# A change to a kernel

A Trainium2 kernel in raw Bass. Each change is traced through the code before it is run; then its result is given, and at the end why.

## The inputs

From the reference program:

~~~python
kernel_name = 'mk_gnn_preln_d2_gnn_r8_460af6'
~~~

The reference program's inputs, by name, type and shape:

~~~text
x: float32 [1250, 512]
src: int32 [21250]
dst: int32 [21250]
node_vec1: float32 [1250, 1]
L0_gnn_f_w1: float32 [64, 16]
L0_gnn_f_b1: float32 [16]
L0_gnn_f_w2: float32 [16, 16]
L0_gnn_f_b2: float32 [16]
L0_gnn_s1_w: float32 [4, 16, 512]
L0_gnn_s1_b: float32 [4, 512]
L0_gnn_b1_w: float32 [4, 16, 512]
L0_gnn_b1_b: float32 [4, 512]
L0_gnn_wq: float32 [4, 512, 512]
L0_gnn_bq: float32 [4, 512]
L0_gnn_wk: float32 [4, 512, 512]
L0_gnn_bk: float32 [4, 512]
L0_gnn_wv: float32 [4, 512, 512]
L0_gnn_bv: float32 [4, 512]
L0_gnn_wo: float32 [4, 512, 512]
L0_gnn_bo: float32 [4, 512]
L0_gnn_s2_w: float32 [4, 16, 512]
L0_gnn_s2_b: float32 [4, 512]
L0_gnn_b2_w: float32 [4, 16, 512]
L0_gnn_b2_b: float32 [4, 512]
L0_gnn_m_w1: float32 [4, 512, 512]
L0_gnn_m_b1: float32 [4, 512]
L0_gnn_m_w2: float32 [4, 512, 512]
L0_gnn_m_b2: float32 [4, 512]
L1_gnn_W1: float32 [512, 512]
L1_gnn_b1: float32 [512]
L1_gnn_W2: float32 [512, 512]
L1_gnn_b2: float32 [512]
~~~

## The kernel

This version passes the check below. Parts that the changes do not touch are left out, as marked.

~~~python
from contextlib import ExitStack
import concourse.bass as bass
from concourse import mybir
ALU = mybir.AluOpType
ACT = mybir.ActivationFunctionType
F32 = mybir.dt.float32
F32R = mybir.dt.float32r
F16 = mybir.dt.float16
BF16 = mybir.dt.bfloat16
I32 = mybir.dt.int32
AX_X = mybir.AxisListType.X
N = 1250
D = 512
E = 21250
L = 4
H = 4
DH = D // H
C = 16
NFREQ = 32
T = 125
NT = N // T
W = 2 * T
NC = NT // 2
KD = D // 128
EC = E // T
TRIO = 3
ECP = EC + TRIO
KC = 96
UNITS = 2 * H
PROJECTED = [1, 2, 3, 4, 0]
EPS = 1e-5
SCALE = DH ** -0.5
LN_AT = 1e-19
BIG = 1e38
FLOOR = 1e30
MAGIC = 1.5 * 2.0 ** 23
COLS = [(0, 512), (512, 1024), (1024, N)]
PIECES = [(0, 4), (4, 8), (8, NT)]
AHEAD = 2
AHEAD_OF = "sb y yT yTp zC v_e ct ct_t ct_e ttr Te zB k_e Tp q_st qg wa vt".split()
LOW_ROWS = 112
def build(nc, x, src, dst, node_vec1, f_w1, f_b1, f_w2, f_b2, s1_w, s1_b, b1_w, b1_b, wq, bq, wk, bk, wv, bv,
          wo, bo, s2_w, s2_b, b2_w, b2_b, m_w1, m_b1, m_w2, m_b2, g_W1, g_b1, g_W2, g_b2, out):
    counts_dram = nc.dram_tensor("counts_scratch", [N, N], F32, kind="Internal").ap()
    q_dram = nc.dram_tensor("q_scratch", [NC, 128, KD * W], F32, kind="Internal").ap()
    bias_dram = nc.dram_tensor("edge_bias_scratch", [N, N], F32, kind="Internal").ap()
    with ExitStack() as ctx:
        at = [(nc.sbuf_base + 31) // 32 * 32]
        def place(name, shape, dt, where):
            return nc.alloc_sbuf_tensor_at(name, shape, dt, offset=where)
        def region(nbytes):
            start = at[0]
            at[0] += (nbytes + 31) // 32 * 32
            assert at[0] <= nc.sbuf_usable_end, at[0]
            return start
        def sb(name, shape, dt=F32):
            n = 1
            for k in shape[1:]:
                n *= k
            return place(name, shape, dt, region(n * (2 if dt in (F16, BF16) else 4)))
        def sem(name):
            return ctx.enter_context(nc.semaphore(name))
# ... lines 63 to 65 left out
        V = place("V", [T, 2, NT, D], F32R, r_kv + 2 * 4 * KD * N)
        pbuf = sb("pbuf", [T, 2 * N])
        P = pbuf[:, :].rearrange("p (b n) -> p b n", b=2)
# ... lines 69 to 71 left out
        PT = place("PT", [T, 2, 2, NT, W], F32R, r_pt)
        wa = place("wa", [128, 3, 2, KD, D], F32R, r_pt)
        WV, WK, WQ = (wa[:, i] for i in range(3))
# ... lines 75 to 78 left out
        WO = wm[:, 0]
        WOS = place("WOS", [128, 2, KD, D], F32R, r_wm)
# ... lines 81 to 124 left out
        def packer(start, end):
            cur = [start]
            def pack(name, shape, dt=F32):
                here = cur[0]
                n = 1
                for k in shape[1:]:
                    n *= k
                cur[0] += (n * (2 if dt in (F16, BF16) else 4) + 31) // 32 * 32
                assert cur[0] <= end + 31, (name, cur[0] - start)
                return place(name, shape, dt, here)
            return pack
# ... lines 136 to 192 left out
        ps = ctx.enter_context(nc.psum_tensor("ps", [128, 8, 512], F32))
        psf = ps[:, :, :].rearrange("p b n -> p (b n)")
        ACC = (0, 1536)
# ... lines 196 to 200 left out
        CONSTS = 16
        EARLY_CONSTS = 8
# ... lines 203 to 213 left out
        def rows(ap2):
            return ((0, LOW_ROWS), (LOW_ROWS, T))
        def settled(eng):
            eng.sem_inc(s["settled"], 1)
        @block.sync
        def _(sp):
            def move(to, of, name):
                for a, b in ((0, LOW_ROWS), (LOW_ROWS, T)):
                    sp.dma_start(to[a:b], of[a:b]).then_inc(s[name], 16)
# ... lines 223 to 236 left out
            def load_w(slot, w, name):
                sp.dma_start(slot, w.rearrange("(k p) n -> p k n", p=128)).then_inc(s[name], 16)
            def lay(w, l):
                return w[bass.ds(l, 1)].rearrange("a k n -> (a k) n") if not isinstance(l, int) else w[l]
            def row(b, l):
                return b[bass.ds(l, 1), :] if not isinstance(l, int) else b[l:l + 1, :]
            def load_attn(l, to):
                load_w(to[:, 0], lay(wv, l), "ldA")
                load_w(to[:, 1], lay(wk, l), "ldA")
                load_w(to[:, 2], lay(wq, l), "ldA")
                sp.dma_start(bvb[:, :], row(bv, l).to_broadcast([T, D])).then_inc(s["ldA"], 16)
            def load_ln(l, sw, sbias, bw, bbias):
                for q in (0, 32, 64):
                    sp.dma_start(lnw[q:q + C, 0, :], lay(sw, l)).then_inc(s["ldLN"], 16)
                    sp.dma_start(lnw[q + C:q + C + 1, 0, :], row(sbias, l)).then_inc(s["ldLN"], 16)
                    sp.dma_start(lnw[q:q + C, 1, :], lay(bw, l)).then_inc(s["ldLN"], 16)
                    sp.dma_start(lnw[q + C:q + C + 1, 1, :], row(bbias, l)).then_inc(s["ldLN"], 16)
            def load_o(l):
                load_w(WO, lay(wo, l), "ldO")
            def load_m(l):
                load_w(wm[:, 2], lay(m_w1, l), "ldM")
            def load_output_biases(l):
                sp.wait_ge(s["v_mm"], 2 * NC * (l + 1))
                sp.dma_start(bob[:, :], row(bo, l).to_broadcast([T, D])).then_inc(s["ldB"], 16)
                sp.dma_start(b2b[:, :], row(m_b2, l).to_broadcast([T, D])).then_inc(s["ldB"], 16)
            def load_bias(g, u):
                for a, b in ((0, LOW_ROWS), (LOW_ROWS, T)):
                    start = g * W + u * T + a
                    view = bias_dram[bass.ds(start, b - a), :] if not isinstance(g, int) else bias_dram[start:start + b - a, :]
                    sp.dma_start(bt[a:b, u, :], view).then_inc(s[f"st{u}"], 16)
            def q_view(c):
                return q_dram[c] if isinstance(c, int) else q_dram[bass.ds(c, 1)].rearrange("a p n -> (a p) n")
# ... lines 269 to 278 left out
            def load_counts(i):
                move(c_rows[i % 2], counts_dram[i * T:(i + 1) * T, :], f"c_ld{i % 2}")
            def bias_row(i):
                sp.wait_ge(s["bdone"], i + 1)
                move(bias_dram[i * T:(i + 1) * T, :], b_rows[i % 2], f"bst_out{i % 2}")
                if i + 2 < NT:
                    load_counts(i + 2)
# ... lines 286 to 288 left out
            def load_x(tiles):
                for i in tiles:
                    move(xs[:, i, :] if i < 8 else ztmp[:, i - 8, :], x[i * T:(i + 1) * T, :], "g_x")
            def layer(l, last, first=False):
# ... lines 293 to 318 left out
                with sp.Fori(0, NC - 1) as g:
                    G = l * NC + g
# ... lines 321 to 364 left out
        def _(pool):
# ... lines 366 to 419 left out
            def split_ln(i):
                pool.wait_ge(s["ldLN"], 192 * (i + 1))
                pool.wait_ge(s["sb"], AHEAD + NC * i)
                settled(pool)
                g.tensor_copy(lnS[:, :, :], lnw[:, :, :]).then_inc(s["lnhi"], 1)
                pool.wait_ge(s["lnhi"], i + 1)
                settled(pool)
                q = slice(32, 32 + C + 1)
                g.tensor_tensor(lnS[q, :, :], lnw[q, :, :], lnS[q, :, :].bitcast(F32), ALU.subtract).then_inc(s["lnS"], 1)
                pool.wait_ge(s["lnS"], i + 1)
                settled(pool)
            def cond_chunk(f, c):
                pool.wait_ge(s["sb"], AHEAD + f)
                settled(pool)
                g.tensor_copy(condc[:, :], condS[:, bass.ds(c * W, W)].bitcast(F32)).then_inc(s["condc"], 1)
# ... lines 435 to 437 left out
            def q_head(l, g_, h):
                G = l * NC + g_
                if isinstance(g_, int) and g_ == 0:
                    pool.wait_ge(s["q_e"], KD * NC * l + KD * (NC - 1) + h + 1)
                else:
                    pool.wait_ge(s["q_ld"], 16 * ((NC - 1) * l + g_))
                settled(pool)
                g.tensor_copy(qg[:, 0, h, :], qc[:, h, :]).then_inc(s["qgh"], 1)
                pool.wait_ge(s["qgh"], H * G + h + 1)
                settled(pool)
                g.tensor_tensor(qg[:, 1, h, :], qc[:, h, :], qg[:, 0, h, :].bitcast(F32), ALU.subtract).then_inc(s["qg"], 1)
            def v_split(l, n, us=range(2)):
                for u in us:
                    i = 2 * (l * NC + n) + u
                    pool.wait_ge(s["vt"], AHEAD + i + 1)
                    settled(pool)
                    vh, vl = (V[:, a, 2 * PROJECTED[n] + u, :] for a in range(2))
                    g.tensor_copy(vh, ztmp[:, u, :]).then_inc(s["vhi"], 1)
                    pool.wait_ge(s["vhi"], i + 1)
                    g.tensor_tensor(vl, ztmp[:, u, :], vh.bitcast(F32), ALU.subtract).then_inc(s["v_e"], 1)
            def attn_bias(l, g_):
                pool.wait_ge(s["ldB"], 32 * (l + 1))
                pool.wait_ge(s["xn"], 2 * NC * l + NC)
                settled(pool)
                for u in range(2):
                    i = 2 * g_ + u
                    z_i = z[:, i, :] if isinstance(i, int) else z[:, bass.ds(i, 1), :].rearrange("p a d -> p (a d)")
                    g.tensor_tensor(z_i, z_i, bob[:, :], ALU.add).then_inc(s["zb"], 1)
# ... lines 466 to 476 left out
            def mlp_bias(l, c):
                pool.wait_ge(s["ldB"], 32 * (l + 1))
                pool.wait_ge(s["xn"], 2 * NC * l + NC + c + 1)
                settled(pool)
                for i in (2 * c, 2 * c + 1):
                    g.tensor_tensor(z[:, i, :], z[:, i, :], b2b[:, :], ALU.add).then_inc(s["zm"], 1)
            def add_x(c):
                pool.wait_ge(s["g_x"], 32 * NT)
                pool.wait_ge(s["zC"], AHEAD + 2 * NC * (L - 1) + 2 * (c + 1))
                settled(pool)
                for i in (2 * c, 2 * c + 1):
                    g.tensor_tensor(z[:, i, :], z[:, i, :], xs[:, i, :] if i < 8 else ztmp[:, i - 8, :], ALU.add).then_inc(s["zx"], 1)
            def h_low(l, c, js):
                for j in js:
                    pool.wait_ge(s["hraw"], KD * (l * NC + c) + j + 1)
                    settled(pool)
                    g.tensor_tensor(hT[:, 1, j, :], qc[:, j, :], hT[:, 0, j, :].bitcast(F32), ALU.subtract).then_inc(s["h_e"], 1)
            def layer(l, last):
# ... lines 495 to 501 left out
                with pool.Fori(0, NC - 1) as g_:
                    G = l * NC + g_
# ... lines 504 to 512 left out
                for c in range(NC):
                    h_low(l, c, (0, 1))
                    if c + 2 < NC:
                        cond_chunk(2 * NC * l + NC + c + 2, c + 2)
                    elif c + 2 == NC and not last:
                        split_ln(2 * l + 2)
                        cond_chunk(2 * NC * (l + 1), PROJECTED[0])
                    h_low(l, c, (2, 3))
                    if c + 1 < NC:
                        mlp_bias(l, c + 1)
                    if last and c > 0:
                        add_x(c - 1)
                    if c == 1:
                        pool.wait_ge(s["wmS"], 2 * l + 2)
                    if 0 < c < 4 and not (last and c > 1):
                        split_wa(wa_raw, l + 1, c - 1, 0 if last else 3 - c, 32 if last else 64, KD)
            for i in range(2):
                pool.wait_ge(s[f"cnt_out{i}"], NT * 16)
            with pool.Fori(0, L - 1) as l:
                layer(l, False)
            layer(L - 1, True)
            add_x(NC - 1)
            g.memset(ones[:, :], 1.0).then_inc(s["onesr"], 1)
        @block.scalar
        def _(act):
            sc = nc.scalar
            act.wait_ge(s["emb_f"], 1)
            sc.activation(embT[:, :], phr[:, :], ACT.Sin, scale=6.2831850).then_inc(s["emb"], 1)
            act.wait_ge(s["consts"], CONSTS)
            act.wait_ge(s["emb_h"], 3)
            act.wait_ge(s["small_ld"], 16 * 5)
            sc.activation(h1T[:, :], psf[0:C, ACC[1]:ACC[1] + N], ACT.Silu, bias=fb[:, 0:1]).then_inc(s["h1"], 1)
            sc.preload_act_table_set("natural_log_exp_and_others")
            act.wait_ge(s["cond_mm"], 3)
            for a, b in COLS:
                sc.activation(condT[0:C, a:b], psf[0:C, ACC[1] + a:ACC[1] + b], ACT.Identity, bias=fb[:, 1:2]).then_inc(s["condT"], 1)
            def count_out(t):
                act.wait_ge(s["ct_mm"], t + 1)
                if t >= 2:
                    act.wait_ge(s["ct_t"], AHEAD + 3 * (t - 1))
                sc.activation(ct[t % 2], psf[0:T, ACC[t % 2]:ACC[t % 2] + N], ACT.Copy, accum_out=deg[:, t:t + 1]).then_inc(s["ct"], 1)
            def blocks_out(t):
                if t >= 2:
                    act.wait_ge(s[f"cnt_out{t % 2}"], 32 * (t // 2))
                for p, (a, b) in enumerate(PIECES):
                    act.wait_ge(s["ct_t"], AHEAD + (t * 3 + p + 1))
                    sc.activation(cblk[t % 2][:, a:b, :], ps_q[0:T, p % 2, 0:(b - a) * T].rearrange("p (t n) -> p t n", n=T),
                                  ACT.Copy).then_inc(s["ct_e"], 1)
            def bias_halves(i):
                act.wait_ge(s[f"c_ld{i % 2}"], 32 * (i // 2 + 1))
                if i >= 2:
                    act.wait_ge(s[f"bst_out{i % 2}"], 32 * (i // 2))
                sc.activation(b_rows[i % 2][:, :], c_rows[i % 2][:, :], ACT.Ln, bias=ln_at[:, :]).then_inc(s["bln"], 1)
                act.wait_ge(s["bln"], i + 1)
                sc.activation(c_rows[i % 2][:, :], c_rows[i % 2][:, :], ACT.Relu, bias=big[:, :], scale=-BIG).then_inc(s["bmask"], 1)
            def split_wa_hi():
                act.wait_ge(s["ldA"], 64)
                for i in (2, 1, 0):
                    sc.activation(wa[:, i, 0], wm[:, i], ACT.Copy).then_inc(s["wa_hi"], 1)
            def node_relu():
                act.wait_ge(s["i_st"], 2)
                sc.activation(dis_a[:, :], mv_all[:, :, 1], ACT.Ln, bias=eps[:, :]).then_inc(s["i_st"], 1)
                act.wait_ge(s["i_st"], 3)
                sc.activation(dis0[:, :], dis_a[:, :], ACT.Exp, scale=-0.5).then_inc(s["i_st"], 1)
                act.wait_ge(s["i_st"], 9)
                for t in range(NT):
                    sc.activation(z[:, t, :], z[:, t, :], ACT.Relu, bias=dis_b[:, t:t + 1], scale=dis[:, t:t + 1]).then_inc(s["z0"], 1)
            count_out(0)
            node_relu()
            split_wa_hi()
            for t in range(1, NT):
                count_out(t)
                blocks_out(t - 1)
            def rsqrt0(f):
                act.wait_ge(s["stats"], f + 1)
                sc.activation(lnv[:, :], mv[:, :, 1], ACT.Ln, bias=eps[:, :]).then_inc(s["lnv"], 1)
                act.wait_ge(s["lnv"], f + 1)
                sc.activation(r0[:, :], lnv[:, :], ACT.Exp, scale=-0.5).then_inc(s["r0"], 1)
            def front_relu(c):
                f = 2 * NC * L + c
                act.wait_ge(s["g_nb"], c + 1)
                act.wait_ge(s["yTp"], AHEAD + 2 * f - 2)
                for u in range(2):
                    e = sc.activation((xn if c % 2 else y)[:, u, :], z[:, 2 * c + u, :], ACT.Relu, bias=nt_a[:, u:u + 1], scale=rstd[:, u:u + 1])
                e.then_inc(s["y"], 1)
            def yT_out(f, yT=yT):
                for a in range(2):
                    act.wait_ge(s["yTp"], AHEAD + 2 * f + a + 1)
                    sc.activation(yT[:, 0, 2 * a:2 * a + 2].rearrange("p k n -> p (k n)"), ps_yT[:, a, 0:2 * W],
                                  ACT.Copy).then_inc(s["yThi"], 1)
            def q_out(l, n):
                act.wait_ge(s["q_st"], AHEAD + 16 * (l * (NC - 1) + n))
                act.wait_ge(s["qg"], AHEAD + H * NC * l)
                for j in range(KD):
                    if j % 2 == 0:
                        act.wait_ge(s["q_mm"], KD * (l * NC + n) + j + 2)
                        settled(act)
                    sc.activation(qc[:, j, :], ps_q[:, j // 2, (j % 2) * W:(j % 2 + 1) * W], ACT.Identity,
                                  bias=cols[:, bass.ds(l * KD + j, 1)], scale=SCALE).then_inc(s["q_e"], 1)
            def k_out(l, n):
                c = PROJECTED[n]
                for j in range(KD):
                    if j % 2 == 0:
                        act.wait_ge(s["k_mm"], KD * (l * NC + n) + j + 2)
                        settled(act)
                    sc.activation(kT[:, 0, j, c * W:(c + 1) * W], ps_yT[:, j // 2, (j % 2) * W:(j % 2 + 1) * W], ACT.Identity,
                                  bias=cols[:, bass.ds(l * KD + (L * KD + j), 1)]).then_inc(s["khi"], 1)
            def h_out(l, c):
                for j in range(KD):
                    act.wait_ge(s["h_mm"], KD * (l * NC + c) + (j | 1) + 1)
                    for o, name in ((hT[:, 0, j, :], "hhi"), (qc[:, j, :], "hraw")):
                        sc.activation(o, ps_q[:, j // 2, (j % 2) * W:(j % 2 + 1) * W], ACT.Relu,
                                      bias=cols[:, bass.ds(2 * L * KD + l * KD + j, 1)]).then_inc(s[name], 1)
            def split_m(l):
                act.wait_ge(s["ldM"], 16 * (l + 1))
                act.wait_ge(s["PV"], H * NC * (l + 1))
                sc.activation(wmS[:, 0, 0], wm[:, 2], ACT.Copy).then_inc(s["wm_hi"], 1)
                act.wait_ge(s["ldM2"], 16 * (l + 1))
                sc.activation(wmS[:, 1, 0], m2r[:, :, :], ACT.Copy).then_inc(s["wm_hi"], 1)
            def exp_unit(U, u):
                act.wait_ge(s["ttr"], AHEAD + U + 1)
                if u is not None:
                    sc.activation(P[:, u, :], P[:, u, :], ACT.Exp, bias=nmx[:, u:u + 1], scale=-1.0,
                                  accum_out=den[:, u:u + 1]).then_inc(s["exp"], 1)
            def turn_out(U, h, u):
                for i, (a, b) in enumerate(PIECES):
                    act.wait_ge(s["Tp"], AHEAD + 3 * U + i + 1)
                    sc.activation(PT[:, h % 2, 0, a:b, u * T:(u + 1) * T],
                                  ps_T[0:T, i, 0:(b - a) * T].rearrange("p (t n) -> p t n", n=T), ACT.Copy).then_inc(s["Thi"], 1)
            def attn_out(G, h):
                act.wait_ge(s["PV"], H * G + h + 1)
                sc.activation(outTg[:, h, :], ps_q[:, h % 2, 0:W], ACT.Copy).then_inc(s["oTh"], 1)
            def unit(G, k, last):
                turn_out(UNITS * G + k, k // 2, k % 2)
                if k + 2 < UNITS or not last:
                    exp_unit(UNITS * G + k + 2, k % 2)
            def attn_first(G, before):
                unit(G, 0, False)
                if before:
                    attn_out(G - 1, H - 1)
                unit(G, 1, False)
            def attn_rest(G, last, norm=None):
                for k in range(2, UNITS):
                    unit(G, k, last)
                    if k % 2:
                        attn_out(G, k // 2 - 1)
                    if last and k == UNITS - 1:
                        rsqrt0(norm)
            def degrees():
                act.wait_ge(s["g_dg"], 1)
                sc.activation(dis_a[:, :], dis_b[:, :], ACT.Ln).then_inc(s["g_dg"], 1)
                act.wait_ge(s["g_dg"], 2)
                sc.activation(dis0[:, :], dis_a[:, :], ACT.Exp, scale=-0.5).then_inc(s["g_dg"], 1)
            def layer(l, last, first=False):
                f = 2 * NC * l
                act.wait_ge(s["zm"], 2 * NC * l)
                for n in range(NC - 1):
                    yT_out(f + n, yT if n % 2 else yTb)
                    rsqrt0(f + n + 1)
                    q_out(l, n)
                    k_out(l, n)
                    if first:
                        for i in (2 * n, 2 * n + 1):
                            bias_halves(i)
                yT_out(f + NC - 1, yTb)
                q_out(l, NC - 1)
                k_out(l, NC - 1)
                if first:
                    for i in (NT - 2, NT - 1):
                        bias_halves(i)
                if last:
                    degrees()
                exp_unit(UNITS * NC * l, 0)
                exp_unit(UNITS * NC * l + 1, 1)
                attn_first(l * NC, False)
                with act.Fori(0, NC - 1) as g_:
                    attn_rest(l * NC + g_, False)
                    attn_first(l * NC + g_ + 1, True)
                f2 = 2 * NC * l + NC
                attn_rest(l * NC + NC - 1, True, f2)
                attn_out(l * NC + NC - 1, H - 1)
                split_m(l)
                if last:
                    for c in range(NC):
                        yT_out(f2 + c)
                        rsqrt0(f2 + c + 1)
                        if c == NC - 1:
                            front_relu(0)
                        h_out(l, c)
                    rsqrt0(f2 + NC + 1)
                    front_relu(1)
                else:
                    with act.Fori(0, NC) as c:
                        yT_out(f2 + c)
                        rsqrt0(f2 + c + 1)
                        h_out(l, c)
            rsqrt0(0)
            blocks_out(NT - 1)
            layer(0, False, True)
            with act.Fori(1, L - 1) as l:
                layer(l, False)
            layer(L - 1, True)
            fg = 2 * NC * L
            yT_out(fg)
            for c in range(NC):
                if c + 1 < NC:
                    yT_out(fg + c + 1, yT2 if c % 2 == 0 else yT)
                if c + 2 < NC:
                    rsqrt0(fg + c + 2)
                    front_relu(c + 2)
                for u in range(2):
                    act.wait_ge(s["g_hs_mm"], 2 * c + u + 1)
                    sc.activation(hs[:, 2 * c + u, :], ps_q[0:T, u, :], ACT.Copy, scale=dis[:, 2 * c + u:2 * c + u + 1]).then_inc(s["g_hs"], 1)
            for j in range(KD):
                for p, (a, b) in enumerate(COLS):
                    act.wait_ge(s["g_agd"], 3 * j + p + 1)
                    sc.activation(aggT[:, j, a:b], aggT[:, j, a:b], ACT.Relu,
                                  bias=cols[:, 3 * L * KD + j:3 * L * KD + j + 1]).then_inc(s["g_agT"], 1)
        @block.vector
        def _(dve):
            v = nc.vector
            dve.wait_ge(s["edge_ld"], 16 * 4)
            for i, r in ((0, 128), (1, EC - 128), (2, 128), (3, EC - 128)):
                e = v.tensor_copy(edge_f[0:r, i, :], edge_i[0:r, i, :])
            e.then_inc(s["edge_f"], 1)
            dve.wait_ge(s["consts"], EARLY_CONSTS)
            v.tensor_copy(low[:, :], low_i[:, :]).then_inc(s["prefix"], 1)
            v.tensor_scalar(freq[:, :], freq_i[:, :], 1.0 / 16, None, ALU.mult).then_inc(s["prefix"], 1)
            v.tensor_copy(iota16[:, :], iota_i[:, :]).then_inc(s["prefix"], 1)
            dve.wait_ge(s["prefix"], 2)
            dve.wait_ge(s["edge_f"], 1)
            for hf, r in ((0, 128), (1, EC - 128)):
                v.tensor_reduce(mm_[0:r, hf, 0:1], edge_f[0:r, 2 + hf, :], AX_X, ALU.max)
                v.tensor_reduce(mm_[0:r, hf, 1:2], edge_f[0:r, 2 + hf, :], AX_X, ALU.min)
                v.tensor_scalar(mm_[0:r, hf, 4:5], low[0:r, NT:NT + 1], -1.0, float(ECP - 128 * hf), ALU.mult, ALU.add)
                e = v.tensor_scalar(mm_[0:r, hf, 5:6], low[0:r, NT:NT + 1], float(1 + 128 * hf), None, ALU.add)
            e.then_inc(s["rm"], 1)
            dve.wait_ge(s["rm"], 1)
            for hf, r in ((0, 128), (1, EC - 128)):
                v.tensor_scalar(mm_[0:r, hf, 2:3], mm_[0:r, hf, 1:2], float(-T), None, ALU.add)
                e = v.tensor_scalar(rel[0:r, hf, NT:2 * NT], low[0:r, 0:NT], mm_[0:r, hf, 0:1], None, ALU.is_le)
            e.then_inc(s["rel"], 1)
            dve.wait_ge(s["rel"], 1)
            for hf, r in ((0, 128), (1, EC - 128)):
                e = v.scalar_tensor_tensor(out=rel[0:r, hf, 0:NT], in0=low[0:r, 0:NT], scalar=mm_[0:r, hf, 2:3],
                                           in1=rel[0:r, hf, NT:2 * NT], op0=ALU.is_gt, op1=ALU.mult)
            e.then_inc(s["rel"], 1)
            dve.wait_ge(s["rel"], 2)
            for hf, r in ((0, 128), (1, EC - 128)):
                v.tensor_scalar(cand[0:r, hf, 0:NT], rel[0:r, hf, 0:NT], mm_[0:r, hf, 4:5], None, ALU.mult)
                e = v.tensor_scalar(cand[0:r, hf, NT:2 * NT], rel[0:r, hf, 0:NT], mm_[0:r, hf, 5:6], None, ALU.mult)
            e.then_inc(s["cand"], 1)
            dve.wait_ge(s["edge_t"], 1)
            v.tensor_copy(edgeT[:, :, 0:EC], ps[0:T, 7, 0:2 * EC].rearrange("p (a e) -> p a e", a=2)).then_inc(s["edgeT"], 1)
            dve.wait_ge(s["cand_t"], 1)
            v.tensor_reduce(red[:, :], ps[0:2 * NT, 5, 0:EC], AX_X, ALU.max).then_inc(s["red"], 1)
            dve.wait_ge(s["red_t"], 1)
            n_tab = [0]
            def tab_step(ins):
                n_tab[0] += 1
                ins.then_inc(s["tab"], 1)
                dve.wait_ge(s["tab"], n_tab[0])
            R = [rtab[:, i * NT:(i + 1) * NT] for i in range(6)]
            tab_step(v.tensor_copy(rtab[:, 0:2 * NT], ps[0:1, 5, 256:256 + 2 * NT]))
            tab_step(v.tensor_tensor(R[3], R[0], R[1], ALU.add))
            tab_step(v.tensor_scalar(R[4], R[3], float(-ECP), 1.0, ALU.add, ALU.max))
            tab_step(v.tensor_scalar(R[2], R[0], -1.0, float(ECP), ALU.mult, ALU.add))
            tab_step(v.tensor_scalar(tab[:, 0:NT], R[2], float(ECP - TRIO), None, ALU.min))
            tab_step(v.tensor_scalar(R[1], R[4], 1.0 / TRIO, 1.0 / TRIO, ALU.mult, ALU.add))
            tab_step(v.tensor_scalar(R[5], R[1], MAGIC, -MAGIC, ALU.add, ALU.add))
            tab_step(v.tensor_copy(tab[:, NT:2 * NT], R[5]))
            tab_step(v.memset(rtab[:, 0:2], 0.0))
            for t in range(2, NT, 2):
                tab_step(v.tensor_tensor(rtab[:, t:t + 2], rtab[:, t - 2:t], R[5][:, t - 2:t], ALU.add))
            v.tensor_copy(tab[:, 2 * NT:3 * NT], R[0]).then_inc(s["tabi"], 1)
            dve.wait_ge(s["tabi"], 1)
            dve.wait_ge(s["edgeT"], 1)
            dve.wait_ge(s["prefix"], 3)
            def one_hots(t):
                ring = t % 2
                first = dve.value_load(tab[0:1, t:t + 1], min_val=0, max_val=ECP - TRIO)
                trios = dve.value_load(tab[0:1, NT + t:NT + t + 1], min_val=1, max_val=EC // TRIO + 1)
                before = dve.value_load(tab[0:1, 2 * NT + t:2 * NT + t + 1], min_val=0, max_val=(EC // TRIO + 1) * NT)
                with dve.Fori(0, trios) as i:
                    used = dve.snap((before + i) * TRIO)
                    chunk0 = dve.snap((first + i * TRIO).with_bounds(min_val=0, max_val=ECP - TRIO))
                    for b in range(TRIO):
                        slot = ring * TRIO + b
                        dve.wait_ge(s[f"oh_used{ring}"], used + (b + 1))
                        v.tensor_scalar(oh_dst[:, slot, 0:T], iota16[:, t * T:(t + 1) * T],
                                        edgeT[:, 1, bass.ds(chunk0 + b, 1)], None, ALU.is_equal)
                        v.tensor_scalar(oh_src[:, slot, :], iota16[:, :], edgeT[:, 0, bass.ds(chunk0 + b, 1)], None,
                                        ALU.is_equal).then_inc(s[f"onehot{ring}"], 1)
            def embed():
                dve.wait_ge(s["small_ld"], 16 * 5)
                v.tensor_scalar(ph[:, :], nb[:, :], freq[:, 0:1], offs[:, 0:1], ALU.mult, ALU.add).then_inc(s["emb_u"], 1)
                dve.wait_ge(s["emb_u"], 1)
                v.tensor_scalar(phr[:, :], ph[:, :], MAGIC, -MAGIC, ALU.add, ALU.add).then_inc(s["emb_r"], 1)
                dve.wait_ge(s["emb_r"], 1)
                v.tensor_tensor(phr[:, :], ph[:, :], phr[:, :], ALU.subtract).then_inc(s["emb_f"], 1)
            def columns():
                dve.wait_ge(s["brow_t"], 1)
                v.tensor_scalar(cols[:, 0:L * KD], ps[:, 6, 0:L * KD], SCALE, None, ALU.mult)
                v.tensor_copy(cols[:, L * KD:], ps[:, 6, L * KD:3 * L * KD + KD]).then_inc(s["cols"], 1)
            def node_stats():
                dve.wait_ge(s["x_ld"], 32 * NT)
                for t in range(NT):
                    e = v.bn_stats(stats_all[:, t, :], z[:, t, :])
                e.then_inc(s["i_st"], 1)
                dve.wait_ge(s["i_st"], 1)
                for t in range(NT):
                    e = v.bn_aggr(mv_all[:, t, :], stats_all[:, t, :])
                e.then_inc(s["i_st"], 1)
                dve.wait_ge(s["i_st"], 4)
                v.scalar_tensor_tensor(out=dis_a[:, :], in0=mv_all[:, :, 1], scalar=EPS, in1=dis0[:, :], op0=ALU.add,
                                       op1=ALU.mult).then_inc(s["i_st"], 1)
                dve.wait_ge(s["i_st"], 5)
# ... lines 830 to 837 left out
            def split_wa_lo(i):
                dve.wait_ge(s["wa_hi"], 3 - i)
                v.tensor_tensor(wa[:, i, 1], wm[:, i], wa[:, i, 0].bitcast(F32), ALU.subtract).then_inc(s["wa"], 1)
            def edge_bias(i):
                dve.wait_ge(s["bln"], i + 1)
                dve.wait_ge(s["bmask"], i + 1)
                v.tensor_tensor(b_rows[i % 2][:, :], b_rows[i % 2][:, :], c_rows[i % 2][:, :], ALU.subtract).then_inc(s["bdone"], 1)
            def cond_split():
                dve.wait_ge(s["consts"], CONSTS)
                dve.wait_ge(s["condT"], 3)
                v.tensor_copy(condS[0:C + 1, :], condT[:, :])
                v.tensor_copy(condS[32:32 + C + 1, :], condT[:, :]).then_inc(s["condS0"], 1)
                dve.wait_ge(s["condS0"], 1)
                v.tensor_tensor(condS[64:64 + C + 1, :], condT[:, :], condS[0:C + 1, :].bitcast(F32), ALU.subtract).then_inc(s["condS"], 1)
# ... lines 852 to 862 left out
            def front_stats(f, c):
                for u in range(2):
                    e = v.bn_stats(stats[:, u, :], tile_of(c, u))
                e.then_inc(s["bn"], 1)
                dve.wait_ge(s["bn"], f + 1)
                settled(dve)
                for u in range(2):
                    e = v.bn_aggr(mv[:, u, :], stats[:, u, :])
                e.then_inc(s["stats"], 1)
            def tile_of(c, u):
                i = 2 * c + u
                return z[:, i, :] if isinstance(i, int) else z[:, bass.ds(i, 1), :].rearrange("p a d -> p (a d)")
            def front_norm(f, c):
                front_rstd(f)
                for u in range(2):
                    e = v.tensor_scalar(xn[:, u, :], tile_of(c, u), mv[:, u, 0:1], rstd[:, u:u + 1], ALU.subtract, ALU.mult)
                e.then_inc(s["xn"], 1)
            def front_rstd(f):
                dve.wait_ge(s["r0"], f + 1)
                dve.wait_ge(s["stats"], f + 1)
                v.scalar_tensor_tensor(out=nt_a[:, :], in0=mv[:, :, 1], scalar=EPS, in1=r0[:, :], op0=ALU.add,
                                       op1=ALU.mult).then_inc(s["nw"], 1)
                dve.wait_ge(s["nw"], 4 * f + 1)
                v.tensor_tensor(nt_b[:, :], nt_a[:, :], r0[:, :], ALU.mult).then_inc(s["nw"], 1)
                dve.wait_ge(s["nw"], 4 * f + 2)
                v.tensor_scalar(nt_c[:, :], nt_b[:, :], -0.5, 1.5, ALU.mult, ALU.add).then_inc(s["nw"], 1)
                dve.wait_ge(s["nw"], 4 * f + 3)
                v.tensor_tensor(rstd[:, :], nt_c[:, :], r0[:, :], ALU.mult).then_inc(s["nw"], 1)
                dve.wait_ge(s["nw"], 4 * f + 4)
            def front_mod(f):
                dve.wait_ge(s["sb"], AHEAD + f + 1)
                dve.wait_ge(s["xn"], f + 1)
                dve.wait_ge(s["yTp"], AHEAD + 2 * f)
                for u in range(2):
                    e = v.scalar_tensor_tensor(out=y[:, u, :], in0=ps_sb[:, u, 0, :], scalar=1.0, in1=xn[:, u, :],
                                               op0=ALU.add, op1=ALU.mult)
                e.then_inc(s["ysc"], 1)
                dve.wait_ge(s["ysc"], f + 1)
                for u in range(2):
                    e = v.tensor_tensor(y[:, u, :], y[:, u, :], ps_sb[:, u, 1, :], ALU.add)
                e.then_inc(s["y"], 1)
            def yT_low(f, yT=yT):
                for a in range(2):
                    dve.wait_ge(s["yThi"], 2 * f + a + 1)
                    v.tensor_tensor(yT[:, 1, 2 * a:2 * a + 2].rearrange("p k n -> p (k n)"), ps_yT[:, a, 0:2 * W],
                                    yT[:, 0, 2 * a:2 * a + 2].bitcast(F32).rearrange("p k n -> p (k n)"),
                                    ALU.subtract).then_inc(s["yT"], 1)
            def split_m(l, i):
                dve.wait_ge(s["wm_hi"], 2 * l + i + 1)
                v.tensor_tensor(wmS[:, i, 1], m2r[:, :, :] if i else wm[:, 2], wmS[:, i, 0].bitcast(F32), ALU.subtract).then_inc(s["wmS"], 1)
            def k_out(l, n):
                c = PROJECTED[n]
                for j in range(KD):
                    if j % 2 == 0:
                        dve.wait_ge(s["khi"], KD * (l * NC + n) + j + 2)
                        settled(dve)
                    v.scalar_tensor_tensor(out=kT[:, 1, j, c * W:(c + 1) * W], in0=ps_yT[:, j // 2, (j % 2) * W:(j % 2 + 1) * W],
                                           scalar=cols[:, bass.ds(l * KD + (L * KD + j), 1)],
                                           in1=kT[:, 0, j, c * W:(c + 1) * W].bitcast(F32), op0=ALU.add,
                                           op1=ALU.subtract).then_inc(s["k_e"], 1)
            def v_out(l, n, u):
                dve.wait_ge(s["ldA"], 64 * (l + 1))
                dve.wait_ge(s["v_mm"], 2 * (l * NC + n) + u + 1)
                dve.wait_ge(s["v_e"], AHEAD + 2 * (l * NC + n) - 1 + u)
                v.tensor_tensor(ztmp[:, u, :], ps_q[0:T, u, :], bvb[:, :], ALU.add).then_inc(s["vt"], 1)
            def score_max(G, U, u, first):
                dve.wait_ge(s["S"], U + 1)
                dve.wait_ge(s[f"st{u}"], 32 * (G + 1))
                if not first:
                    dve.wait_ge(s["Tp"], AHEAD + (3 * (U - 1)))
                settled(dve)
                v.tensor_tensor_reduce(out=P[:, u, :], in0=ps_S, in1=bt[:, u, :], scale=-1.0, scalar=FLOOR,
                                       op0=ALU.add, op1=ALU.min, accum_out=nmx[:, u:u + 1]).then_inc(s["ttr"], 1)
            def normalise(U, u):
                dve.wait_ge(s["exp"], U + 1)
                v.tensor_scalar(dmx[:, u:u + 1], den[:, u:u + 1], 1e-30, None, ALU.max).then_inc(s["dmx"], 1)
                dve.wait_ge(s["dmx"], U + 1)
                v.reciprocal(rden[:, u:u + 1], dmx[:, u:u + 1]).then_inc(s["rden"], 1)
                dve.wait_ge(s["rden"], U + 1)
                v.tensor_scalar(P[:, u, :], P[:, u, :], rden[:, u:u + 1], None, ALU.mult).then_inc(s["P"], 1)
            def turn_low(U, h, u):
                for i, (a, b) in enumerate(PIECES):
                    dve.wait_ge(s["Thi"], 3 * U + i + 1)
                    o = PT[:, h % 2, :, a:b, u * T:(u + 1) * T]
                    v.tensor_tensor(o[:, 1], ps_T[0:T, i, 0:(b - a) * T].rearrange("p (t n) -> p t n", n=T),
                                    o[:, 0].bitcast(F32), ALU.subtract).then_inc(s["Te"], 1)
            def out_low(G, h):
                dve.wait_ge(s["oTh"], H * G + h + 1)
                v.tensor_tensor(outTl[:, h, :], ps_q[:, h % 2, 0:W], outTg[:, h, :].bitcast(F32), ALU.subtract).then_inc(s["oT"], 1)
            def attn_add(l, g_):
                G = l * NC + g_
                for u in range(2):
                    dve.wait_ge(s["zb"], 2 * G + u + 1)
                    dve.wait_ge(s["wo_mm"], 2 * G + u + 1)
                    v.tensor_tensor(tile_of(g_, u), ps_q[0:T, u, :], tile_of(g_, u), ALU.add).then_inc(s["zB"], 1)
            def mlp_add(l, c, yT=yT):
                a = l * NC + c
                for u in range(2):
                    dve.wait_ge(s["zm"], 2 * a + u + 1)
                    dve.wait_ge(s["o_mm"], 2 * a + u + 1)
                    v.tensor_tensor(tile_of(c, u), ps_q[0:T, u, :], tile_of(c, u), ALU.add).then_inc(s["zC"], 1)
                    if u == 0:
                        yT_low(2 * NC * l + NC + c + 1, yT)
            def unit(G, k, last):
                n = k + 2
                if n < UNITS or not last:
                    score_max(G + n // UNITS, UNITS * G + n, n % 2, False)
                turn_low(UNITS * G + k, k // 2, k % 2)
                if n < UNITS or not last:
                    normalise(UNITS * G + n, n % 2)
            def attn_first(l, g_, before):
                for k in range(2):
                    unit(l * NC + g_, k, False)
                    if before and k == 0:
                        out_low(l * NC + g_ - 1, H - 1)
                if before:
                    attn_add(l, g_ - 1)
            def attn_rest(l, g_, last):
                for k in range(2, UNITS):
                    unit(l * NC + g_, k, last)
                    if k % 2:
                        out_low(l * NC + g_, k // 2 - 1)
            def front_relu(c):
                f = 2 * NC * L + c
                dve.wait_ge(s["zx"], 2 * (c + 1))
                front_stats(f, c)
                front_rstd(f)
                v.scalar_tensor_tensor(out=nt_a[:, :], in0=mv[:, :, 0], scalar=-1.0, in1=rstd[:, :], op0=ALU.mult,
                                       op1=ALU.mult).then_inc(s["g_nb"], 1)
            def degrees():
                v.tensor_scalar(dis_b[:, :], deg[:, :], 1.0, None, ALU.add).then_inc(s["g_dg"], 1)
                dve.wait_ge(s["g_dg"], 3)
                v.tensor_tensor(dis_a[:, :], dis_b[:, :], dis0[:, :], ALU.mult).then_inc(s["g_dg"], 1)
                dve.wait_ge(s["g_dg"], 4)
                v.tensor_tensor(dis_a[:, :], dis_a[:, :], dis0[:, :], ALU.mult).then_inc(s["g_dg"], 1)
                dve.wait_ge(s["g_dg"], 5)
                v.tensor_scalar(dis_b[:, :], dis_a[:, :], -0.5, 1.5, ALU.mult, ALU.add).then_inc(s["g_dg"], 1)
                dve.wait_ge(s["g_dg"], 6)
                v.tensor_tensor(dis[:, :], dis_b[:, :], dis0[:, :], ALU.mult).then_inc(s["g_dg"], 1)
                dve.wait_ge(s["g_dg"], 7)
            def project(l, n):
                f, c = 2 * NC * l + n + 1, PROJECTED[n + 1]
                front_stats(f, c)
                front_norm(f, c)
                front_mod(f)
                k_out(l, n)
                v_out(l, n, 0)
                yT_low(f, yTb if n % 2 else yT)
                v_out(l, n, 1)
            def layer(l, last, first=False):
                f = 2 * NC * l
                dve.wait_ge(s["zC"], AHEAD + f)
                settled(dve)
                for n in range(NC - 1):
                    project(l, n)
                    if first:
                        for i in (2 * n, 2 * n + 1):
                            edge_bias(i)
                k_out(l, NC - 1)
                if last:
                    degrees()
                U = UNITS * NC * l
                v_out(l, NC - 1, 0)
                score_max(l * NC, U, 0, True)
                v_out(l, NC - 1, 1)
                if first:
                    edge_bias(NT - 2)
                normalise(U, 0)
                score_max(l * NC, U + 1, 1, True)
                if first:
                    edge_bias(NT - 1)
                normalise(U + 1, 1)
                attn_first(l, 0, False)
                with dve.Fori(0, NC - 1) as g_:
                    attn_rest(l, g_, False)
                    attn_first(l, g_ + 1, True)
                attn_rest(l, NC - 1, True)
                f2 = 2 * NC * l + NC
                dve.wait_ge(s["zB"], AHEAD + f + 2 * (NC - 1))
                dve.wait_ge(s["Tp"], AHEAD + 3 * UNITS * NC * (l + 1))
                front_stats(f2, 0)
                front_norm(f2, 0)
                out_low(l * NC + NC - 1, H - 1)
                front_mod(f2)
                split_m(l, 0)
                attn_add(l, NC - 1)
                yT_low(f2)
                split_m(l, 1)
                dve.wait_ge(s["zB"], AHEAD + f + 2 * NC)
                settled(dve)
                with dve.Fori(0, NC - 1) as c:
                    front_stats(f2 + c + 1, c + 1)
                    front_norm(f2 + c + 1, c + 1)
                    front_mod(f2 + c + 1)
                    mlp_add(l, c)
                dve.wait_ge(s["zC"], AHEAD + f + 2 * (NC - 1))
                if last:
                    front_relu(0)
                    front_relu(1)
                else:
                    front_stats(f2 + NC, PROJECTED[0])
                    front_norm(f2 + NC, PROJECTED[0])
                    front_mod(f2 + NC)
                mlp_add(l, NC - 1, yT if last else yTb)
            dve.wait_ge(s["z0"], NT)
            front_stats(0, PROJECTED[0])
            front_norm(0, PROJECTED[0])
            front_mod(0)
            yT_low(0, yTb)
            layer(0, False, True)
            with dve.Fori(1, L - 1) as l:
                layer(l, False)
            layer(L - 1, True)
            fg = 2 * NC * L
            dve.wait_ge(s["zC"], AHEAD + fg)
            for c in range(1, NC):
                if c + 1 < NC:
                    front_relu(c + 1)
                yT_low(fg + c, yT2 if c % 2 else yT)
                if c == 1:
                    for t in range(NT):
                        e = v.tensor_scalar(diags[:, t * T:(t + 1) * T], ident[0:T, 0:T], dis[:, t:t + 1], None, ALU.mult)
                    e.then_inc(s["g_diag"], 1)
            dve.wait_ge(s["g_cnt"], 32 * 6)
            dve.wait_ge(s["g_cnt2"], 32 * 4)
            for t in range(NT):
                e = v.tensor_tensor(counts[t][:, t * T:(t + 1) * T], counts[t][:, t * T:(t + 1) * T], ident[0:T, 0:T], ALU.add)
            e.then_inc(s["g_A"], 1)
            dve.wait_ge(s["wa"], AHEAD + 3 * L + 1)
            dve.wait_ge(s["g_bc"], 1)
            v.tensor_copy(disb[:, :], psf[:, 1536:1536 + N]).then_inc(s["g_disb"], 1)
            dve.wait_ge(s["g_disb"], 1)
            for j in range(KD):
                o = 1536 * (j % 2)
                for p, (a, b) in enumerate(COLS):
                    dve.wait_ge(s["g_ag"], 3 * j + p + 1)
                    v.tensor_tensor(aggT[:, j, a:b], psf[:, o + a:o + b], disb[:, a:b], ALU.mult).then_inc(s["g_agd"], 1)
            for t in range(NT):
                dve.wait_ge(s["g_hs_mm"], NT + t + 1)
                v.tensor_scalar(hs[:, t, :], ps_q[0:T, t % 2, :], dis[:, t:t + 1], None, ALU.mult).then_inc(s["g_hs"], 1)
            for t in range(NT):
                dve.wait_ge(s["g_ft"], t + 1)
                v.scalar_tensor_tensor(out=ztmp[:, t % 2, :], in0=ps[0:T, t % 2, :], scalar=dis[:, t:t + 1], in1=bvb[:, :],
                                       op0=ALU.mult, op1=ALU.add).then_inc(s["g_fin"], 1)
                dve.wait_ge(s["g_fin"], t + 1)
                v.tensor_tensor(z[:, t, :], z[:, t, :], ztmp[:, t % 2, :], ALU.add).then_inc(s["g_fz"], 1)
        @block.tensor
        def _(pe):
            mm = nc.tensor.matmul
            turn = nc.tensor.transpose
            pe.wait_ge(s["ident"], 2)
            pe.wait_ge(s["edge_f"], 1)
            off = 0
            for i, r in ((0, 128), (1, EC - 128), (2, 128), (3, EC - 128)):
                e = turn(ps[0:T, 7, off:off + r], edge_f[0:r, i, :], ident[0:r, 0:r])
                off += r
            e.then_inc(s["edge_t"], 1)
            pe.wait_ge(s["brow_ld"], 16 * 4)
            nb_ = 3 * L * KD + KD
            turn(ps[:, 6, 0:nb_], brow[:, :], ident[0:nb_, 0:nb_]).then_inc(s["brow_t"], 1)
            pe.wait_ge(s["cand"], 1)
            turn(ps[0:2 * NT, 5, 0:128], cand[:, 0, :], ident[:, :])
            turn(ps[0:2 * NT, 5, 128:EC], cand[0:EC - 128, 1, :], ident[0:EC - 128, 0:EC - 128]).then_inc(s["cand_t"], 1)
            pe.wait_ge(s["red"], 1)
            turn(ps[0:1, 5, 256:256 + 2 * NT], red[:, 0:1], ident[0:2 * NT, 0:2 * NT]).then_inc(s["red_t"], 1)
            def trips(t):
                return (pe.value_load(tab[0:1, NT + t:NT + t + 1], min_val=1, max_val=EC // TRIO + 1),
                        pe.value_load(tab[0:1, 2 * NT + t:2 * NT + t + 1], min_val=0, max_val=(EC // TRIO + 1) * NT))
            def open_counts(t):
                if t >= 2:
                    pe.wait_ge(s["ct"], AHEAD + t - 1)
                for a, b in COLS:
                    mm(psf[0:T, ACC[t % 2] + a:ACC[t % 2] + b], zeros16[:, 0:T], zeros16[:, 0:b - a], start=True, stop=False,
                       skip_group_check=True)
            def count_tile(t, trios, before):
                ring, o = t % 2, ACC[t % 2]
                with pe.Fori(0, trios) as i:
                    done = pe.snap((before + i) * TRIO)
                    for q in range(TRIO):
                        slot = ring * TRIO + q
                        pe.wait_ge(s[f"onehot{ring}"], done + (q + 1))
                        for a, b in COLS:
                            e = mm(psf[0:T, o + a:o + b], oh_dst[:, slot, 0:T], oh_src[:, slot, a:b], start=False, stop=False,
                                   skip_group_check=True)
                        e.then_inc(s[f"oh_used{ring}"], 1)
                following = trips(t + 1) if t + 1 < NT else None
                for a, b in COLS:
                    e = mm(psf[0:T, o + a:o + a + 2], zeros16[:, 0:T], zeros16[:, 0:2], start=False, stop=True, skip_group_check=True)
                e.then_inc(s["ct_mm"], 1)
                return following
            def turn_counts(t, p):
                a, b = PIECES[p]
                if p == 0:
                    pe.wait_ge(s["ct"], AHEAD + t + 1)
                if p != 1:
                    pe.wait_ge(s["ct_e"], AHEAD + 3 * t + p // 2)
                for m in range(a, b):
                    e = turn(ps_q[0:T, p % 2, (m - a) * T:(m - a + 1) * T], ct[t % 2][:, m * T:(m + 1) * T], ident[0:T, 0:T])
                e.then_inc(s["ct_t"], 1)
            pe.wait_ge(s["tabi"], 1)
            pe.wait_ge(s["consts"], EARLY_CONSTS + 1)
            first = trips(0)
            open_counts(0)
            following = count_tile(0, *first)
            pe.wait_ge(s["emb"], 1)
            pe.wait_ge(s["small_ld"], 16 * 5)
# ... lines 1169 to 1184 left out
            def product(out_, lhs, rhs, start, stop):
                for i, (a, b) in enumerate(((0, 0), (0, 1), (1, 0))):
                    e = mm(out_, lhs(a), rhs(b), start=start and i == 0, stop=stop and i == 2)
                return e
            def scale_bias(f, i):
                pe.wait_ge(s["condc"], f + 1)
                pe.wait_ge(s["lnS"], i + 1)
                pe.wait_ge(s["y"], AHEAD + f)
                for u in range(2):
                    for a in range(2):
                        e = mm(ps_sb[:, u, a, :], condc[:, u * T:(u + 1) * T], lnS[:, a, :], start=True, stop=True)
                e.then_inc(s["sb"], 1)
# ... lines 1197 to 1207 left out
            def features(out_banks, w, rhs, name, f=None, free=None):
                for j in range(KD):
                    if free is not None and j % 2 == 0:
                        pe.wait_ge(s[free[0]], AHEAD + free[1] - 1 + j // 2)
                    for k in range(KD):
                        if f is not None and j == 0 and k % 2 == 0:
                            pe.wait_ge(s["yT"], AHEAD + 2 * f + k // 2 + 1)
                        e = product(out_banks[:, j // 2, (j % 2) * W:(j % 2 + 1) * W], lambda i: w[:, i, k, j * 128:(j + 1) * 128],
                                    lambda i: rhs[:, i, k, :], k == 0, k == KD - 1)
                    e.then_inc(s[name], 1)
            def nodes(u, lhs, w, blocks=None):
                for k in range(KD):
                    if blocks is not None:
                        pe.wait_ge(s["h_e"], blocks + k + 1)
                    e = product(ps_q[0:T, u, :], lambda i: lhs[:, i, k, u * T:(u + 1) * T], lambda i: w[:, i, k, :],
                                k == 0, k == KD - 1)
                return e
            def project(l, n):
                a, f = l * NC + n, 2 * NC * l + n
                x_ = yT if n % 2 else yTb
                pe.wait_ge(s["wa"], AHEAD + 3 * l + 1)
                features(ps_q, WQ, x_, "q_mm", f, ("vt", 2 * a) if n else ("zC", 2 * NC * l))
                if n < NC - 1:
                    scale_bias(f + 1, 2 * l)
                pe.wait_ge(s["wa"], AHEAD + 3 * l + 2)
                features(ps_yT, WK, x_, "k_mm")
                pe.wait_ge(s["q_e"], KD * (a + 1))
                pe.wait_ge(s["wa"], AHEAD + 3 * (l + 1))
                nodes(0, x_, WV).then_inc(s["v_mm"], 1)
                if n < NC - 1:
                    turn_y(f + 1, KD * (a + 1))
                else:
                    pe.wait_ge(s["k_e"], AHEAD + KD * NC * (l + 1))
                    scores(l * NC, UNITS * NC * l, 0, 0)
                nodes(1, x_, WV).then_inc(s["v_mm"], 1)
                if n == NC - 1:
                    scores(l * NC, UNITS * NC * l + 1, 0, 1)
# ... lines 1245 to 1256 left out
            def scores(G, U, h, u):
                pe.wait_ge(s["qg"], AHEAD + (H * G + h + 1))
                pe.wait_ge(s["ttr"], AHEAD + U)
                for a, b in COLS:
                    e = product(psf[0:T, a:b], lambda i: qg[:, i, h, u * T:(u + 1) * T], lambda i: kT[:, i, h, a:b], True, True)
                e.then_inc(s["S"], 1)
            def turn_probs(U, u):
                pe.wait_ge(s["P"], U + 1)
                pe.wait_ge(s["Te"], AHEAD + 3 * U)
                for p, (a, b) in enumerate(PIECES):
                    for m in range(a, b):
                        e = turn(ps_T[0:T, p, (m - a) * T:(m - a + 1) * T], P[:, u, m * T:(m + 1) * T], ident[0:T, 0:T])
                    e.then_inc(s["Tp"], 1)
# ... lines 1270 to 1282 left out
            def unit(G, k, last):
                n = k + 2
                if n < UNITS or not last:
                    scores(G + n // UNITS, UNITS * G + n, n % UNITS // 2, n % 2)
                turn_probs(UNITS * G + k, k % 2)
            def attn_first(G):
                unit(G, 0, False)
                attend(G - 1, H - 1, 2)
                unit(G, 1, False)
                attn_project(G - 1)
            def attn_rest(G, last):
                for k in range(2, UNITS):
                    unit(G, k, last)
                    attend(G, k // 2 - 1, k % 2)
            def attn_project(G):
                pe.wait_ge(s["oT"], H * (G + 1))
                for u in range(2):
                    for k in range(KD):
                        e = product(ps_q[0:T, u, :], lambda i: (outTg, outTl)[i][:, k, u * T:(u + 1) * T], lambda i: WOS[:, 1 - i, k, :],
                                    k == 0, k == KD - 1)
                    e.then_inc(s["wo_mm"], 1)
# ... lines 1304 to 1385 left out
_P = "L0_gnn_"
_INS = ["x", "src", "dst", "node_vec1"] + [_P + n for n in (
    "f_w1 f_b1 f_w2 f_b2 s1_w s1_b b1_w b1_b wq bq wk bk wv bv wo bo s2_w s2_b b2_w b2_b m_w1 m_b1 m_w2 m_b2").split()] + [
    "L1_gnn_W1", "L1_gnn_b1", "L1_gnn_W2", "L1_gnn_b2"]
def kernel(**inputs):
# ... lines 1391 to 1396 left out
    for name in _INS:
        a = _np.ascontiguousarray(inputs[name])
        arrays[f"in_{name}_dram"] = a
        args.append(nc.dram_tensor(f"in_{name}_dram", a.shape, _mybir.dt.from_np(a.dtype), kind="ExternalInput").ap())
    args.append(nc.dram_tensor("out_0_dram", (N, D), F32, kind="ExternalOutput").ap())
# ... lines 1402 to 1405 left out
~~~

## The check

Each version is built for the chip and then run in the instruction-level simulator with its race detector on. The run must end, and the outputs must be finite and agree with the reference within bounds. A version can fail by a data race, a semaphore race, a deadlock, NaN or inf, wrong values, a read of memory that it has not written, or a refusal by the build. The simulator fills memory that was never written with NaN and refuses most reads of bytes that still belong to an earlier tile.

## Change 1, to the kernel above

~~~diff
--- before.py
+++ after.py
@@ -669,6 +669,8 @@
                 for n in range(NC - 1):
                     yT_out(f + n, yT if n % 2 else yTb)
                     rsqrt0(f + n + 1)
+                    if last and n == 2:
+                        degrees()
                     q_out(l, n)
                     k_out(l, n)
                     if first:
@@ -680,8 +682,6 @@
                 if first:
                     for i in (NT - 2, NT - 1):
                         bias_halves(i)
-                if last:
-                    degrees()
                 exp_unit(UNITS * NC * l, 0)
                 exp_unit(UNITS * NC * l + 1, 1)
                 attn_first(l * NC, False)
@@ -1015,12 +1015,12 @@
                 settled(dve)
                 for n in range(NC - 1):
                     project(l, n)
+                    if last and n == 1:
+                        degrees()
                     if first:
                         for i in (2 * n, 2 * n + 1):
                             edge_bias(i)
                 k_out(l, NC - 1)
-                if last:
-                    degrees()
                 U = UNITS * NC * l
                 v_out(l, NC - 1, 0)
                 score_max(l * NC, U, 0, True)
~~~

### Trace

1. The hunks, in order.
   - Hunk 1 (scalar queue, `layer`): adds `if last and n == 2: degrees()` between `rsqrt0(f + n + 1)` and `q_out(l, n)`. It touches `dis_a`, `dis_b`, `dis0` and semaphore `g_dg`.
   - Hunk 2 (scalar queue): removes `degrees()` after the projection loop, before `exp_unit`.
   - Hunk 3 (vector queue, `layer`): adds `if last and n == 1: degrees()` after `project(l, 1)`, and removes the call after `k_out(l, NC - 1)`. It touches `deg`, `dis_a`, `dis_b`, `dis0`, `dis` and `g_dg`.

2. The handshake inside `degrees`. Vector writes `dis_b` and increments `g_dg` to 1, then stops at `dve.wait_ge(s["g_dg"], 3)`. Scalar waits for 1, writes `dis_a` with Ln (2), waits for 2, writes `dis0` with Exp (3). Vector then goes on through 4, 5, 6 and 7. So Vector stays inside its call until Scalar has reached its own. The printed increments of `g_dg` are all inside these two functions, and `g_dg` is not in `AHEAD_OF`, so no head start is listed for it.

3. Constants for the last layer: NT = 1250/125 = 10, NC = 5, l = 3, base f = 2 * 5 * 3 = 30. `front_stats(f, c)` ends with one increment of `stats`, so after it `stats` is f + 1. Check against the calls: index 0 before layer 0, then 1 to 4 in `project`, 5 before the MLP loop, 6 to 9 in it, 10 for the next layer. The indices are consecutive. On entry to layer 3, index 30 is done and `stats` is 31. `stats` is not in `AHEAD_OF` either.

4. Vector, layer 3, by hand. `project(3, 0)` has f = 31, so `stats` = 32. `project(3, 1)` has f = 32, so `stats` = 33. Then the new `degrees()` runs: `g_dg` becomes 1 and Vector waits for 3. The next `front_stats`, index 33 and `stats` = 34, is in `project(3, 2)`, behind that wait on the same queue.

5. Scalar, layer 3, by hand.
   - n = 0: `rsqrt0(31)` waits for `stats` >= 32, which `project(3, 0)` supplies.
   - n = 1: `rsqrt0(32)` waits for 33, which `project(3, 1)` supplies.
   - n = 2: `yT_out(32, yT)`, then `rsqrt0(33)`, whose first line `act.wait_ge(s["stats"], f + 1)` asks for 34. The added `degrees()` stands after this line.

   Can Scalar reach `degrees` with `stats` at 33? Only if the wait were lower or the call came first, and neither is so.

6. The cycle. Vector needs `g_dg` = 3, which Scalar issues only after passing `stats` >= 34. `stats` = 34 needs `project(3, 2)` on Vector, which stands after the wait for `g_dg` = 3. Each queue takes its instructions in order; the Trainium skill's PSUM page calls the ScalarE and VectorE queues strict FIFO, so neither can slip past its wait. Does another engine raise either count? No printed line outside these functions increments `stats` or `g_dg`. The passing code had no such cycle: Vector had finished `project(3, 3)` before its call.

7. Does something stop earlier? Scalar's work up to `k_out(3, 1)` needs Vector only through `project(3, 1)`: `front_rstd(32)` needs `r0` >= 33, which Scalar's `rsqrt0(32)` at n = 1 gives before its `q_out`. Vector's `k_out(l, 1)` then needs `khi` from Scalar's n = 1 trip, which comes before n = 2. So both queues do reach the blocked places.

8. The remaining accesses. `deg` is written by `count_out` through `accum_out`; all ten tiles precede the layers on the scalar queue, and layer 3 follows that by far. `dis_a`, `dis_b` and `dis0` are used by `node_relu` and its tables before layer 0, and the next printed use of `dis` is after the layers. The Ln and Exp calls are the same functions as in `rsqrt0`. `degrees` touches no PSUM, and no operand changes shape, so legality is unaffected. These close, but they do not help the cycle.

9. Weighing. The one fault is the circular wait between `rsqrt0(33)` on Scalar and `degrees` on Vector in layer 3, at `stats` = 33 and `g_dg` = 1. It depends on no timing and occurs on every schedule. Tensor and Pool work that needs later projections then starves too. The forecast is a hang before any output can be completed. The middle lines of some left-out functions do not bear on it, since both `layer` bodies concerned are printed.

Verdict before the run: it deadlocks (chance of passing: 2 in 100).

### Result

The version deadlocked.

~~~text
DeadlockException: Deadlock detected!
simulate(): machine quiescent with 15 timeline(s) still parked — deadlock:
  Core 0: ACT waits for DVE, DVE waits for ACT.
  The program has branches, so an instruction said to be still to come may never run.
  Core 0: ACT is stuck at I-3145 (Activation, kernel.py:588): stats (Sem152) is 33 and must be >= 34. DVE I-6907 (BNStatsAggregate, kernel.py:870) would add 1, but comes 8 i
~~~

## Trying a fix

Step 6 found this cycle: ACT's activation in `rsqrt0(33)` is stuck at `stats` 33, needing 34; the DVE `BNStatsAggregate` named is `front_stats(33, c)`, queued behind `degrees`' wait for `g_dg` 3. The message is cut after "8 i".

~~~diff
--- before.py
+++ after.py
@@ -669,7 +669,7 @@
                 for n in range(NC - 1):
                     yT_out(f + n, yT if n % 2 else yTb)
-                    rsqrt0(f + n + 1)
                     if last and n == 2:
                         degrees()
+                    rsqrt0(f + n + 1)
                     q_out(l, n)
                     k_out(l, n)
~~~

Scalar now gives `g_dg` 3 before asking for `stats` 34. The call must stay after `yT_out(32, yTb)`, because `yT_low(32, yTb)` at the end of Vector's `project(3, 1)` needs `yThi` 65 and 66; it does. Vector then reaches `g_dg` 1 without Scalar's later work. No count changes. The remaining risk is left-out placements: `dis_a`, `dis_b`, `dis0` or `dis` could share bytes with something live during projection, which is unlikely. Chance of passing: 92 in 100.

The patched version passed the check.

The run confirms that the order `yT_out`, `degrees`, `rsqrt0` breaks the cycle, with no race found; the version was not run on a chip. The patch cures the fault and adds no wait: both calls stay inside the projection loop. It gives up only that `rsqrt0(33)` may go before Scalar's half of the handshake. The pass covers the hunks together, and shows no clash in the left-out placements on the simulated run.

## Why change 1 failed

The deciding rule comes from the code: each queue must reach its half of a handshake without needing what lies after the partner's wait. In the passing kernel both calls came after the projection loop, when every `stats` increment that Scalar's loop needs had been issued. The patched order keeps the rule inside the loop. A chip would hang too, since the circular wait is in the program (not run).

The trace in hindsight. Steps 4 and 6 hold, and so do the counts in step 5. One name in step 5 is wrong: it writes "`yT_out(32, yT)`", but n = 2 is even, so the code passes `yTb`. That does not touch the cycle. Step 7's conclusion is borne out by the run, but its list is short: `project(3, 1)` also ends with `yT_low(32, yTb)`, which needs Scalar's `yT_out(32, yTb)` of the n = 2 trip. Scalar issues that before its blocked wait. Step 8's claims on buffers are borne out only as far as the patched version passes the check. Step 6 could speak only for the printed lines on what else raises the two counts; the message, with `stats` at 33 and ACT and DVE waiting for each other, bears the cycle out.

To carry over. When a two-engine handshake is moved, list the waits that stand before each half on its own queue, with their counts, and check that none needs, directly or through another engine, an increment that the partner issues only behind its own wait for this half.
